# A change to a kernel

A Trainium2 kernel in raw Bass. Each change is traced through the code before it is run; then its result is given, and at the end why.

## The inputs

From the reference program:

~~~python
kernel_name = 'mk_adj_preln_d1_adj_r2_39692c'
_drawn_inputs = setup_inputs
def setup_inputs(seed: int=0):
    np.random.seed(seed)
    _w = jnp.asarray
    def _rec_inputs():
        import jax
        import jax.numpy as jnp
        _gk = jax.random.key(seed)
        x = -0.001547 + 1.001 * jax.random.normal(jax.random.fold_in(_gk, 1), (64, 128, 128), jnp.float32)
        _w = (1.0 + jnp.arange(128, dtype=jnp.float32)) ** (-0.5)
        _w = _w / _w.mean()
        _pij = jnp.clip(0.125 * _w[:, None] * _w[None, :], 0.0, 1.0)
        _a = jax.random.uniform(jax.random.fold_in(_gk, 2), (64, 128, 128)) < _pij
        _a = jnp.logical_or(_a, jnp.swapaxes(_a, -1, -2))
        _a = jnp.logical_or(_a, jnp.eye(128, dtype=bool))
        _af = _a.astype(jnp.float32)
        _af = _af * jax.random.uniform(jax.random.fold_in(_gk, 3), (64, 128, 128), jnp.float32, 0.05, 4.99997)
        adj = _af
        return (x, adj)
    x, adj = _rec_inputs()
    def _L0_gnn_setup():
        import jax, jax.numpy as jnp
        import numpy as np
        B, N, NAB, NF, NG = (8, 128, 128, 128, 64)
        CUTOFF = 5.0
        LN2 = float(np.log(2.0))
        def ssp(x):
            return jax.nn.softplus(x) - LN2
        key = jax.random.key(seed)
        ks = jax.random.split(key, 12)
        r = jax.random.normal(ks[0], (B, N, NAB), dtype=jnp.float32)
        e = jax.random.uniform(ks[1], (B, N, N), dtype=jnp.float32) * CUTOFF
        A = (jax.random.uniform(ks[2], (B, N, N)) < 0.3).astype(jnp.float32)
        s = 0.05
        W1 = jax.random.normal(ks[3], (NF, NG), dtype=jnp.float32) * s
        b1 = jnp.zeros((NF,), jnp.float32)
        W2 = jax.random.normal(ks[4], (NF, NF), dtype=jnp.float32) * s
        b2 = jnp.zeros((NF,), jnp.float32)
        Wa = jax.random.normal(ks[5], (NF, NAB), dtype=jnp.float32) * s
        Wd1 = jax.random.normal(ks[6], (NAB, NF), dtype=jnp.float32) * s
        bd1 = jnp.zeros((NAB,), jnp.float32)
        Wd2 = jax.random.normal(ks[7], (NAB, NAB), dtype=jnp.float32) * s
        bd2 = jnp.zeros((NAB,), jnp.float32)
        return {'r': r, 'e': e, 'A': A, 'W1': W1, 'b1': b1, 'W2': W2, 'b2': b2, 'Wa': Wa, 'Wd1': Wd1, 'bd1': bd1, 'Wd2': Wd2, 'bd2': bd2}
    _L0_gnn_all = _L0_gnn_setup()
    _L0_gnn_in = {k: v for k, v in _L0_gnn_all.items() if k in ('W1', 'b1', 'W2', 'b2', 'Wa', 'Wd1', 'bd1', 'Wd2', 'bd2')}
    del _L0_gnn_all
    return {'x': x, 'adj': adj, 'L0_gnn_W1': _L0_gnn_in['W1'], 'L0_gnn_b1': _L0_gnn_in['b1'], 'L0_gnn_W2': _L0_gnn_in['W2'], 'L0_gnn_b2': _L0_gnn_in['b2'], 'L0_gnn_Wa': _L0_gnn_in['Wa'], 'L0_gnn_Wd1': _L0_gnn_in['Wd1'], 'L0_gnn_bd1': _L0_gnn_in['bd1'], 'L0_gnn_Wd2': _L0_gnn_in['Wd2'], 'L0_gnn_bd2': _L0_gnn_in['bd2']}
def setup_inputs(seed=0):
    import zlib
    import numpy as np
    out = dict(_drawn_inputs(seed))
    spreads = {'L0_gnn_b1': (0.0, 0.1),
     'L0_gnn_b2': (0.0, 0.1),
     'L0_gnn_bd1': (0.0, 0.346),
     'L0_gnn_bd2': (0.0, 0.1)}
    factors = {}
    for name, (base, spread) in spreads.items():
        noise = np.random.default_rng([zlib.crc32(name.encode()), seed]).standard_normal(out[name].shape)
        drawn = base * np.exp(spread * noise) if base else spread * noise
        out[name] = jnp.asarray(drawn.astype(out[name].dtype))
    for name, factor in factors.items():
        out[name] = (out[name] * factor).astype(out[name].dtype)
    return out
~~~

## The kernel

This version passes the check below. Lines that stand in the diff are not repeated here, as marked.

~~~python
import numpy as np
import concourse.bass as bass
from concourse import mybir
from contextlib import ExitStack
B, N, F, M = 64, 128, 128, 64
P = 128
GROUPS = 4
ROWS = N // GROUPS
HALF = GROUPS * N
QUARTERS = 4
QT = 4
TILES = QUARTERS * QT
PAIRS = TILES // 2
CHUNKS = 4
RING = 4
R_RING = 4
CUTOFF = 5.0
OFFSETS = np.arange(M, dtype=np.float32) * np.float32(CUTOFF / (M - 1))
WIDTH = OFFSETS[1] - OFFSETS[0]
# ... lines 20 to 30 stand in the diff
def gnn_kernel(nc, x_t, adj_t, distances, weights, out_t):
    fp32 = mybir.dt.float32
    ALU = mybir.AluOpType
    ACT = mybir.ActivationFunctionType
    AX = mybir.AxisListType.X
    squares = nc.dram_tensor("squares", (B, PAIRS, 2, 2, HALF), fp32, kind="Internal").ap()
    ctx = ExitStack()
    with ctx:
        def sb(name, shape, dt=fp32):
            return ctx.enter_context(nc.sbuf_tensor(name, shape, dt))
        def ps(name, shape):
            return ctx.enter_context(nc.psum_tensor(name, shape, fp32))
        def sem(name):
            return ctx.enter_context(nc.semaphore(name))
        weights_sb = sb("weights_sb", [P, sum(COLUMNS.values())])
        def columns_of(name):
            names = list(COLUMNS)
            first = sum(COLUMNS[other] for other in names[:names.index(name)])
            return weights_sb[:, first:first + COLUMNS[name]]
        offs_col = columns_of("neg_offsets")
        b1_col, bd1_col = columns_of("b1"), columns_of("bd1")
        w1_nat = columns_of("w1")
        w1_sb = columns_of("w1_t")
        ident = columns_of("identity")
        wa_sb, w2_sb = columns_of("wa_t"), columns_of("w2_t")
        wd1_sb, wd2_sb = columns_of("wd1_t"), columns_of("wd2_t")
        b2_all, bd2_all = columns_of("b2"), columns_of("bd2")
        b2_col = sb("b2_col", [P, 1])
        w1_abs = sb("w1_abs", [P, M])
        b1_shift = sb("b1_shift", [P, 1])
        power_col = sb("power_col", [P, 1])
        z_bound = sb("z_bound", [P, 2])
        z_most = sb("z_most", [1, 1])
        z_safe = sb("z_safe", [1, 1], mybir.dt.int32)
        x_sb = sb("x_sb", [P, 2, F])
        adj_sb = sb("adj_sb", [P, 2, N])
        adj_sq = sb("adj_sq", [P, N])
        stats = sb("stats", [P, 6])
        mean_var = sb("mean_var", [P, 2])
        var_eps = sb("var_eps", [P, 1])
# ... lines 71 to 83 stand in the diff
        dist_wide = sb("dist_wide", [P, RING, 2, HALF])
        sq_wide = sb("sq_wide", [P, RING, 2, 2, HALF])
        sq = sb("sq", [P, 2, 2, HALF])
        gauss = sb("gauss", [P, 2, 2, HALF])
        soft = sb("soft", [P, CHUNKS * HALF])
        h = sb("h", [P, 2, CHUNKS, HALF])
        factor = sb("factor", [P, R_RING, 2, HALF])
        product = sb("product", [P, CHUNKS, HALF])
        z_ps = ps("z_ps", [P, CHUNKS, HALF])
        filt_ps = ps("filt_ps", [P, CHUNKS, HALF])
        z_all = z_ps[:, :, :].rearrange("p c e -> p (c e)")
        slot_a, slot_b = z_ps[:, CHUNKS - 1, 0:P], z_ps[:, CHUNKS - 1, P:2 * P]
        first_ps = filt_ps[:, 0, 0:P]
# ... lines 97 to 103 stand in the diff
        bound_row = sem("bound_row")
        flag_set = sem("flag_set")
        adj_squared = sem("adj_squared")
        squares_stored = sem("squares_stored")
        dist_in = [sem(f"dist_in_{k}") for k in range(RING)]
        sq_in = [sem(f"sq_in_{k}") for k in range(RING)]
        sq_done = sem("sq_done")
        gauss_done = sem("gauss_done")
        z_ready = sem("z_ready")
        z_taken = sem("z_taken")
        exp_done = sem("exp_done")
        clamp_done = sem("clamp_done")
        ln_done = sem("ln_done")
        h_done = sem("h_done")
        half_a = sem("half_a")
        half_b = sem("half_b")
        filt_a = sem("filt_a")
        filt_b = sem("filt_b")
# ... lines 122 to 145 stand in the diff
            return 16 * copies * ((PAIRS // RING) * b + p // RING + 1)
        block = ctx.enter_context(nc.Block())
# ... lines 148 to 156 stand in the diff
                    sp.dma_start(dist_wide[u * M:(u + 1) * M, p % RING, :, :],
                                 distances[b, p // 2, u, t:t + 2, :].partition_broadcast(M)).then_inc(dist_in[p % RING], 16)
            def store_squares(b):
                sp.wait_ge(adj_squared, b + 1)
                for k in range(QUARTERS):
                    for u in range(2):
                        rows = adj_sq[(2 * k + u) * 16:(2 * k + u + 1) * 16, :]
                        to = squares[b, 2 * k:2 * k + 2, u, :, :].rearrange("p t (r e) -> p (t r) e", e=N)
                        sp.dma_start(to, rows).then_inc(squares_stored, 16)
# ... lines 166 to 172 stand in the diff
                    if not last or ahead < PAIRS:
                        sp.wait_ge(sq_done, g + 3)
                        load_dist(b + ahead // PAIRS, ahead % PAIRS)
                    if p == 2 and not last:
                        store_squares(b + 1)
                    ahead = p + RING
                    if not last or ahead < PAIRS:
                        if ahead == PAIRS:
# ... lines 181 to 191 stand in the diff
            sp.dma_start(weights_sb[:, :], weights).then_inc(weights_in, 16)
            load_dist(0, 1)
            store_squares(0)
            load_dist(0, 2)
            load_dist(0, 3)
# ... lines 197 to 203 stand in the diff
                load_dist(0, p)
# ... lines 205 to 237 stand in the diff
                pool.wait_ge(filt_taken, TAKEN_CREDIT - 2 * (R_RING - 1) + 2 * t)
# ... lines 239 to 300 stand in the diff
                    if not last:
# ... lines 302 to 323 stand in the diff
                if c == 1:
                    dve.wait_ge(filt_a, A_CREDIT + g + 1)
                else:
                    dve.wait_ge(filt_b, B_CREDIT + 3 * g + (c + 3) // 2)
                dve.wait_ge(factor_done, b * TILES + n + 1)
# ... lines 329 to 338 stand in the diff
                dve.wait_ge(exp_done, g + 1)
                nc.vector.tensor_scalar(soft[:, :], soft[:, :], EXP_CEILING, None, ALU.min).then_inc(clamp_done, 1)
            def softplus(g, buf):
                dve.wait_ge(ln_done, g + 1)
                nc.vector.scalar_tensor_tensor(out=h[:, buf, :, :].rearrange("p c e -> p (c e)"), in0=z_all,
                                               scalar=b1_shift[:, 0:1], in1=soft[:, :],
# ... lines 345 to 379 stand in the diff
            own(nc.vector.scalar_tensor_tensor(out=z_bound[:, 1:2], in0=b1_col[:, :], scalar=-1.0, in1=b1_col[:, :],
                                               op0=ALU.mult, op1=ALU.max))
# ... lines 382 to 416 stand in the diff
                if used is not None:
                    act.wait_ge(gauss_done, used)
                act.wait_ge(dist_in[p % RING], loads_of(b, p, 2))
                nc.scalar.activation(sq[:, p % 2, :, :], dist_wide[:, p % RING, :, :], ACT.Square,
                                     bias=offs_col[:, 0:1]).then_inc(sq_done, 1)
            def gaussians(b, p):
                act.wait_ge(sq_done, PAIRS * b + p + 1)
                nc.scalar.activation(gauss[:, p % 2, :, :], sq[:, p % 2, :, :], ACT.Exp, scale=COEFF).then_inc(gauss_done, 1)
            def exp_z(g, safe_z, read):
                act.wait_ge(z_ready, 2 * g + 2)
                if read is not None:
                    act.wait_ge(h_done, read)
                nc.scalar.activation(soft[:, :], z_all, ACT.Exp,
                                     bias=b1_col[:, 0:1]).then_inc(z_taken if safe_z else exp_done, 1)
            def ln_z(g, buf, safe_z):
                act.wait_ge(filt_a, A_CREDIT - 1 + g)
                act.wait_ge(filt_b, B_CREDIT - 3 + 3 * g)
                if safe_z:
                    act.wait_ge(z_taken, g + 1)
                    nc.scalar.activation(h[:, buf, :, :].rearrange("p c e -> p (c e)"), soft[:, :], ACT.Ln, bias=0.5,
                                         scale=0.5).then_inc(h_done, 1)
                else:
                    act.wait_ge(clamp_done, g + 1)
# ... lines 440 to 450 stand in the diff
                    more = not last or p + 2 < PAIRS
                    over = (p + 2) // PAIRS
                    if more:
                        square(b + over, (p + 2) % PAIRS, g + 1)
                    ln_z(g, p % 2, safe_z)
                    if more:
                        gaussians(b + over, (p + 2) % PAIRS)
                    if p == STEP_EXP:
                        exp_hidden(slots_before(b) + 1)
                    if p == STEP_LN:
                        ln_hidden(b + 1)
                    if not last or p + 1 < PAIRS:
                        exp_z(g + 1, safe_z, g + 1)
            nc.scalar.preload_act_table_set("natural_log_exp_and_others")
            act.wait_ge(cleared, 4)
            act.wait_ge(weights_in, WEIGHTS)
            for p in range(2):
                square(0, p, None)
                gaussians(0, p)
            act.wait_ge(flag_set, 1)
            safe = act.value_load(z_safe[0:1, 0:1], min_val=0, max_val=1)
            with act.If(safe > 0):
                exp_z(0, True, None)
                with act.Fori(0, B - 1) as b:
                    batch(b, False, True)
                batch(B - 1, True, True)
            with act.Else():
                exp_z(0, False, None)
                with act.Fori(0, B - 1) as b:
                    batch(b, False, False)
                batch(B - 1, True, False)
            exp_hidden(slots_before(B - 1) + 3)
            ln_hidden(B + 1)
        @block.tensor
        def _(pe):
            def filter1(buf, c):
                t, u = c // 2, c % 2
                rows = slice(u * M, (u + 1) * M)
                return nc.tensor.matmul(z_ps[:, c, :], w1_sb[rows, :], gauss[rows, buf, t, :], start=True, stop=True)
            def filter2(buf, c, part, first):
                rows = slice(part * M, (part + 1) * M)
# ... lines 492 to 518 stand in the diff
                more = not last or p + 2 < PAIRS
                pe.wait_ge(h_done, g + 1)
                pe.wait_ge(filt_taken, TAKEN_CREDIT - 3 + CHUNKS * g)
                filter2(buf, 0, low, True).then_inc(half_a, 1)
                pe.wait_ge(filt_taken, TAKEN_CREDIT - 2 + CHUNKS * g)
                filter2(buf, 1, high, True).then_inc(half_b, 1)
                pe.wait_ge(filt_taken, TAKEN_CREDIT - 1 + CHUNKS * g)
                filter2(buf, 2, low, True).then_inc(half_a, 1)
                pe.wait_ge(half_a, 3 * g + 1)
                filter2(buf, 0, high, False).then_inc(filt_b, 1)
                pe.wait_ge(half_b, g + 1)
                filter2(buf, 1, low, False).then_inc(filt_a, 1)
                pe.wait_ge(half_a, 3 * g + 2)
# ... lines 532 to 538 stand in the diff
                pe.wait_ge(filt_taken, TAKEN_CREDIT + CHUNKS * g)
                filter2(buf, 3, low, True).then_inc(half_a, 1)
                if more:
                    if p == SLOT_FIRST:
                        pe.wait_ge(slot_done, slots_before(b) + 2 - last)
                    if p == SLOT_SECOND:
                        pe.wait_ge(slot_done, slots_before(b) + 4 - 2 * last)
                    filter1(buf, 3).then_inc(z_ready, 1)
                    filter1(buf, 2).then_inc(z_ready, 1)
                pe.wait_ge(half_a, 3 * g + 3)
# ... lines 549 to 555 stand in the diff
            nc.tensor.matmul(bound_ps, z_bound[:, 0:1], ident[:, :], start=True, stop=True).then_inc(bound_row, 1)
            nc.tensor.transpose(b2_ps, b2_all[:, :], ident[:, :]).then_inc(slot_ready, 1)
            transpose_x(0, first_ps)
            pe.wait_ge(gauss_done, 1)
            filter1(0, 0)
            filter1(0, 1)
            filter1(0, 2).then_inc(z_ready, 1)
            filter1(0, 3).then_inc(z_ready, 1)
            pe.wait_ge(slot_done, 2)
            project(first_ps)
            pe.wait_ge(slot_done, FIRST_SLOTS)
            pe.wait_ge(flag_set, 1)
            pe.wait_ge(z_taken, 1)
            pe.wait_ge(gauss_done, 2)
            filter1(1, 0)
# ... lines 571 to 582 stand in the diff
    from concourse.bass_utils import run_bass_kernel_spmd
    distances = adj.reshape(B, GROUPS, QUARTERS, QT, 2, N).transpose(0, 2, 4, 3, 1, 5).reshape(B, QUARTERS, 2, QT, HALF)
    parts = {
        "neg_offsets": np.tile(-OFFSETS, 2).reshape(P, 1), "b1": L0_gnn_b1.reshape(P, 1), "bd1": L0_gnn_bd1.reshape(P, 1),
        "w1": L0_gnn_W1, "w1_t": np.tile(L0_gnn_W1.T, (2, 1)), "identity": np.eye(P, dtype=np.float32),
        "wa_t": L0_gnn_Wa.T, "w2_t": L0_gnn_W2.T, "wd1_t": L0_gnn_Wd1.T, "wd2_t": L0_gnn_Wd2.T,
        "b2": np.tile(L0_gnn_b2, (P, 1)), "bd2": np.tile(L0_gnn_bd2, (P, 1)),
    }
    arrays = {
        "x_t": x.transpose(1, 0, 2), "adj_t": adj.transpose(2, 0, 1), "distances": distances,
        "weights": np.concatenate([parts[name] for name in COLUMNS], axis=1),
    }
    arrays = {k: np.ascontiguousarray(v) for k, v in arrays.items()}
    nc = bacc.Bacc("TRN2", target_bir_lowering=False, num_devices=1)
    args = [nc.dram_tensor(k, v.shape, mybir.dt.from_np(v.dtype), kind="ExternalInput").ap() for k, v in arrays.items()]
    out_t = nc.dram_tensor("out_t", (P, B, F), mybir.dt.float32, kind="ExternalOutput").ap()
    gnn_kernel(nc, *args, out_t)
    got = run_bass_kernel_spmd(nc, [arrays], core_ids=[0]).results[0]["out_t"]
    return np.ascontiguousarray(got.transpose(1, 0, 2))
~~~

## The check

Each version is built for the chip and then run in the instruction-level simulator with its race detector on. The run must end, and the outputs must be finite and agree with the reference within bounds. A version can fail by a data race, a semaphore race, a deadlock, NaN or inf, wrong values, a read of memory that it has not written, or a refusal by the build. The simulator fills memory that was never written with NaN and refuses most reads of bytes that still belong to an earlier tile.

## Change 1, to the kernel above

~~~diff
--- before.py
+++ after.py
@@ -20,11 +20,12 @@
 COEFF = float(np.float32(-0.5) / (WIDTH * WIDTH))
 LN2 = 0.6931471805599453
 EXP_CEILING = 2.0 ** 60
+HIDDEN_CEILING = 40.0
 SAFE_Z = 40.0
 EPS = 1e-5
 SLOT_FIRST, SLOT_SECOND = 2, 5
-STEP_STATS, STEP_NORM, STEP_SQUARE_A = 0, 1, 1
-STEP_EXP, STEP_CEILING, STEP_LN, STEP_SOFTPLUS = 3, 3, 4, 4
+STEP_STATS, STEP_EXP, STEP_LN = 6, 3, 4
+TILE_X_BD2, TILE_SQUARES, TILE_RSTD, TILE_NORM = 0, 1, 2, 3
 SLOTS = 4
 COLUMNS = {"neg_offsets": 1, "b1": 1, "bd1": 1, "w1": M, "w1_t": F, "identity": P, "wa_t": F, "w2_t": F,
            "wd1_t": F, "wd2_t": F, "b2": F, "bd2": F}
@@ -71,13 +72,13 @@
         rstd = sb("rstd", [P, 1])
         xn = sb("xn", [P, F])
         xnt = sb("xnt", [P, N])
-        rft_next = sb("rft_next", [P, N])
-        rft = sb("rft", [P, N])
-        zeros = sb("zeros", [P, N])
-        x_bd2 = sb("x_bd2", [P, 4, F])
-        y_now = sb("y_now", [P, N])
-        yt = sb("yt", [P, N])
-        zd = sb("zd", [P, N])
+        xc = sb("xc", [P, F])
+        rft = sb("rft", [P, 2, N])
+        x_bd2 = sb("x_bd2", [P, 2, F])
+        yt = sb("yt", [P, 2, N])
+        bd1_over = sb("bd1_over", [P, 1])
+        zd_low = sb("zd_low", [P, N])
+        zd_over = sb("zd_over", [P, N])
         soft_d = sb("soft_d", [P, N])
         hd = sb("hd", [P, N])
         out_sb = sb("out_sb", [P, F])
@@ -97,7 +98,7 @@
         bound_ps = filt_ps[0:1, 1, 0:P]
         b2_ps = filt_ps[:, 2, 0:P]
         weights_in = sem("weights_in")
-        batch_in = sem("batch_in")
+        batch_in = [sem("batch_in_even"), sem("batch_in_odd")]
         cleared = sem("cleared")
         own_step = sem("own_step")
         bound_ready = sem("bound_ready")
@@ -122,24 +123,26 @@
         filt_taken = sem("filt_taken")
         factor_done = sem("factor_done")
         summed = sem("summed")
-        y_ready = sem("y_ready")
-        rft_set = sem("rft_set")
+        x_bd2_done = sem("x_bd2_done")
         slot_ready = sem("slot_ready")
         slot_done = sem("slot_done")
+        stats_done = sem("stats_done")
         mean_done = sem("mean_done")
+        centred = sem("centred")
+        aggregating = sem("aggregating")
         var_ready = sem("var_ready")
         rstd_done = sem("rstd_done")
         xn_done = sem("xn_done")
         soft_d_exp = sem("soft_d_exp")
-        soft_d_cut = sem("soft_d_cut")
-        soft_d_ln = sem("soft_d_ln")
         hd_done = sem("hd_done")
         out_written = sem("out_written")
-        A_CREDIT, B_CREDIT, TAKEN_CREDIT, Y_CREDIT, OUT_CREDIT = 2, 6, 16, 1, 32
+        A_CREDIT, B_CREDIT, TAKEN_CREDIT, SUM_CREDIT, X_CREDIT, OUT_CREDIT = 2, 6, 16, 4, 1, 32
         FIRST_SLOTS = 3
         LOADS = 16 * 2
         WEIGHTS = 16
         STORES = 16 * 2 * QUARTERS
+        def loads_to(b, odd):
+            return LOADS // 2 * (b - odd) + LOADS
         def slots_before(b):
             return FIRST_SLOTS + SLOTS * b
         def loads_of(b, p, copies):
@@ -148,9 +151,9 @@
         @block.sync
         def _(sp):
             def load(b, buf):
-                sp.dma_start(x_sb[:, buf, :], x_t[:, b, :]).then_inc(batch_in, 16)
+                sp.dma_start(x_sb[:, buf, :], x_t[:, b, :]).then_inc(batch_in[buf], 16)
                 flat = distances[b, :, :, :, :].rearrange("k u t (r e) -> (k u t r) e", e=N)
-                sp.dma_start(adj_sb[:, buf, :], flat).then_inc(batch_in, 16)
+                sp.dma_start(adj_sb[:, buf, :], flat).then_inc(batch_in[buf], 16)
             def load_dist(b, p):
                 t = 2 * (p % 2)
                 for u in range(2):
@@ -166,7 +169,7 @@
             def load_squares(b, p):
                 sp.dma_start(sq_wide[:, p % RING, :, :, :],
                              squares[b, p, :, :, :].partition_broadcast(P)).then_inc(sq_in[p % RING], 16)
-            def batch(b, following, last):
+            def batch(b, odd, following, last):
                 for p in range(PAIRS):
                     g = b * PAIRS + p
                     ahead = p + 6
@@ -181,11 +184,10 @@
                             sp.wait_ge(squares_stored, STORES * (b + 2))
                         sp.wait_ge(factor_done, 2 * g + 2)
                         load_squares(b + ahead // PAIRS, ahead % PAIRS)
-                    if p == SLOT_FIRST + 1 and following is not None:
-                        sp.wait_ge(xn_done, b + 1)
+                    if p == 0 and following is not None:
+                        sp.wait_ge(centred, b + 1)
                         sp.wait_ge(adj_squared, b + 1)
-                        sp.wait_ge(rstd_done, b + 1)
-                        load(following, b % 2)
+                        load(following, odd)
             sp.sem_inc(out_written, OUT_CREDIT)
             load_dist(0, 0)
             load(0, 0)
@@ -197,7 +199,7 @@
             sp.wait_ge(squares_stored, STORES)
             for p in range(RING):
                 load_squares(0, p)
-            sp.wait_ge(batch_in, LOADS)
+            sp.wait_ge(batch_in[0], LOADS)
             load(1, 1)
             for p in range(RING, RING + 2):
                 sp.wait_ge(sq_done, p - RING + 1)
@@ -205,33 +207,39 @@
             def store(b, count):
                 sp.wait_ge(slot_done, count)
                 sp.dma_start(out_t[:, b, :], out_sb[:, :]).then_inc(out_written, 16)
-            batch(0, 2, False)
-            with sp.Fori(1, B - 2) as b:
-                batch(b, b + 2, False)
-                store(b - 1, slots_before(b + 1))
-            batch(B - 2, None, False)
+            batch(0, 0, 2, False)
+            batch(1, 1, 3, False)
+            store(0, slots_before(2))
+            with sp.Fori(2, B - 3, 2) as even:
+                for odd in range(2):
+                    batch(even + odd, odd, even + odd + 2, False)
+                    store(even + odd - 1, slots_before(even + odd + 1))
+            batch(B - 2, 0, None, False)
             store(B - 3, slots_before(B - 1))
-            batch(B - 1, None, True)
+            batch(B - 1, 1, None, True)
             store(B - 2, slots_before(B - 1) + 2)
             store(B - 1, slots_before(B - 1) + 4)
             sp.wait_ge(out_written, OUT_CREDIT + 16 * B)
         @block.gpsimd
         def _(pool):
-            def norm_help(b):
-                nc.gpsimd.tensor_tensor(x_bd2[:, b % 4, :], x_sb[:, b % 2, :], bd2_all[:, :], ALU.add)
+            def add_bd2(b, odd):
+                nc.gpsimd.tensor_tensor(x_bd2[:, odd, :], x_sb[:, odd, :], bd2_all[:, :], ALU.add).then_inc(x_bd2_done, 1)
+            def square_adj(b, odd, stored):
+                if stored is not None:
+                    pool.wait_ge(squares_stored, stored)
+                nc.gpsimd.tensor_tensor(adj_sq[:, :], adj_sb[:, odd, :], adj_sb[:, odd, :],
+                                        ALU.mult).then_inc(adj_squared, 1)
+            def centre(b, odd):
                 pool.wait_ge(var_ready, b + 1)
                 nc.gpsimd.tensor_tensor(rstd[:, :], var_eps[:, :], power_col[:, :], ALU.pow).then_inc(rstd_done, 1)
-            def square_adj(b, stored):
-                if stored is not None:
-                    pool.wait_ge(squares_stored, stored)
-                nc.gpsimd.tensor_tensor(adj_sq[:, :], adj_sb[:, b % 2, :], adj_sb[:, b % 2, :],
-                                        ALU.mult).then_inc(adj_squared, 1)
-            def take_rft(b):
-                pool.drain()
-                pool.wait_ge(slot_done, slots_before(b))
-                nc.gpsimd.tensor_tensor(rft[:, :], rft_next[:, :], zeros[:, :], ALU.add).then_inc(rft_set, 1)
-                pool.wait_ge(rft_set, b + 1)
-            def factors(b, n):
+                nc.gpsimd.tensor_tensor(xc[:, :], x_sb[:, odd, :], mean_var[:, 0:1].broadcast_to([P, F]),
+                                        ALU.subtract).then_inc(centred, 1)
+            def normalise(b):
+                pool.wait_ge(rstd_done, b + 1)
+                pool.wait_ge(centred, b + 1)
+                nc.gpsimd.tensor_tensor(xn[:, :], xc[:, :], rstd[:, 0:1].broadcast_to([P, F]),
+                                        ALU.mult).then_inc(xn_done, 1)
+            def factors(b, odd, n):
                 t = b * TILES + n
                 p = n // 2
                 pool.wait_ge(sq_in[p % RING], loads_of(b, p, 1))
@@ -239,62 +247,66 @@
                 nc.gpsimd.tensor_tensor(
                     factor[:, n % R_RING, :, :].rearrange("p u (c j) -> p u c j", c=GROUPS),
                     sq_wide[:, p % RING, :, n % 2, :].rearrange("p u (c j) -> p u c j", c=GROUPS),
-                    rft[:, None, None, :].broadcast_to([P, 2, GROUPS, N]), ALU.mult).then_inc(factor_done, 1)
-            def batch(b, last):
-                take_rft(b)
+                    rft[:, odd, None, None, :].broadcast_to([P, 2, GROUPS, N]), ALU.mult).then_inc(factor_done, 1)
+            def batch(b, odd, last):
+                pool.wait_ge(slot_done, slots_before(b))
                 for n in range(TILES):
-                    factors(b, n)
+                    factors(b, odd, n)
+                    if n == TILE_X_BD2:
+                        add_bd2(b, odd)
                     if last:
                         continue
-                    if n == 2 * STEP_STATS + 1:
-                        pool.wait_ge(batch_in, LOADS * (b + 2))
-                        norm_help(b + 1)
-                    if n == 2 * STEP_SQUARE_A + 1:
-                        square_adj(b + 1, STORES * (b + 1))
-            pool.wait_ge(batch_in, LOADS)
-            square_adj(0, None)
+                    if n == TILE_SQUARES:
+                        pool.wait_ge(batch_in[1 - odd], loads_to(b + 1, 1 - odd))
+                        square_adj(b + 1, 1 - odd, STORES * (b + 1))
+                    if n == TILE_RSTD:
+                        centre(b + 1, 1 - odd)
+                    if n == TILE_NORM:
+                        normalise(b + 1)
+            pool.sem_inc(x_bd2_done, X_CREDIT)
+            pool.sem_inc(xn_done, X_CREDIT)
+            pool.wait_ge(batch_in[0], LOADS)
+            square_adj(0, 0, None)
             pool.wait_ge(weights_in, WEIGHTS)
             pool.wait_ge(cleared, 4)
-            norm_help(0)
-            with pool.Fori(0, B - 1) as b:
-                batch(b, False)
-            batch(B - 1, True)
+            centre(0, 0)
+            normalise(0)
+            with pool.Fori(0, B - 3, 2) as even:
+                for odd in range(2):
+                    batch(even + odd, odd, False)
+            batch(B - 2, 0, False)
+            batch(B - 1, 1, True)
         @block.vector
         def _(dve):
             dve.sem_inc(filt_taken, TAKEN_CREDIT)
-            nc.vector.memset(yt[:, :], 0.0).then_inc(cleared, 1)
-            nc.vector.memset(x_bd2[:, 3, :], 0.0).then_inc(cleared, 1)
-            nc.vector.memset(zeros[:, :], 0.0).then_inc(cleared, 1)
+            dve.sem_inc(summed, SUM_CREDIT)
+            nc.vector.memset(yt[:, :, :], 0.0).then_inc(cleared, 1)
+            nc.vector.memset(x_bd2[:, 1, :], 0.0).then_inc(cleared, 1)
+            nc.vector.memset(hd[:, :], 0.0).then_inc(cleared, 1)
             nc.vector.memset(power_col[:, :], -0.5).then_inc(cleared, 1)
-            def norm_stats(b):
-                nc.vector.bn_stats(stats[:, :], x_sb[:, b % 2, :])
-                dve.drain()
+            def norm_stats(b, odd):
+                nc.vector.bn_stats(stats[:, :], x_sb[:, odd, :]).then_inc(stats_done, 1)
+            def norm_mean(b):
+                dve.wait_ge(stats_done, b + 1)
+                dve.wait_ge(xn_done, X_CREDIT + b)
+                dve.sem_inc(aggregating, 1)
                 nc.vector.bn_aggr(mean_var[:, :], stats[:, :]).then_inc(mean_done, 1)
+            def norm_var(b):
                 dve.wait_ge(mean_done, b + 1)
                 nc.vector.tensor_scalar(var_eps[:, :], mean_var[:, 1:2], EPS, None, ALU.add).then_inc(var_ready, 1)
-            def normalise(b):
-                dve.wait_ge(rstd_done, b + 1)
-                nc.vector.tensor_scalar(xn[:, :], x_sb[:, b % 2, :], mean_var[:, 0:1], rstd[:, 0:1],
-                                        ALU.subtract, ALU.mult).then_inc(xn_done, 1)
             def take_x(src):
                 nc.vector.tensor_scalar(xnt[:, :], src, 0.0, None, ALU.max).then_inc(slot_done, 1)
-            def take_rf(b, src):
-                if b is not None:
-                    dve.wait_ge(rft_set, b)
-                nc.vector.tensor_copy(rft_next[:, :], src).then_inc(slot_done, 1)
+            def take_rf(odd, src):
+                nc.vector.tensor_copy(rft[:, odd, :], src).then_inc(slot_done, 1)
             def take_hidden(src):
-                nc.vector.tensor_scalar(zd[:, :], src, bd1_col[:, 0:1], None, ALU.add).then_inc(slot_done, 1)
-            def cut_hidden(turn):
-                dve.wait_ge(soft_d_exp, turn)
-                nc.vector.tensor_scalar(soft_d[:, :], soft_d[:, :], EXP_CEILING, None, ALU.min).then_inc(soft_d_cut, 1)
-            def softplus_hidden(turn):
-                dve.wait_ge(soft_d_ln, turn)
-                nc.vector.scalar_tensor_tensor(out=hd[:, :], in0=zd[:, :], scalar=-LN2, in1=soft_d[:, :],
-                                               op0=ALU.add, op1=ALU.max).then_inc(hd_done, 1)
-            def take_out(b, src, written):
+                nc.vector.tensor_scalar(zd_over[:, :], src, bd1_over[:, 0:1], 0.0, ALU.add, ALU.max)
+                nc.vector.tensor_scalar(zd_low[:, :], src, bd1_col[:, 0:1], HIDDEN_CEILING, ALU.add,
+                                        ALU.min).then_inc(slot_done, 1)
+            def take_out(b, odd, src, written):
+                dve.wait_ge(x_bd2_done, X_CREDIT + b + 1)
                 dve.wait_ge(out_written, written)
-                nc.vector.tensor_tensor(out_sb[:, :], src, x_bd2[:, b % 4, :], ALU.add).then_inc(slot_done, 1)
-            def slot(b, p, last):
+                nc.vector.tensor_tensor(out_sb[:, :], src, x_bd2[:, odd, :], ALU.add).then_inc(slot_done, 1)
+            def slot(b, odd, p, last):
                 if p == SLOT_FIRST:
                     dve.wait_ge(slot_ready, slots_before(b) + 2 - last)
                     take_hidden(slot_b)
@@ -302,22 +314,9 @@
                         take_x(slot_a)
                 if p == SLOT_SECOND:
                     dve.wait_ge(slot_ready, slots_before(b) + 4 - 2 * last)
-                    take_out(b + 3, slot_b, 16 * b + 16)
+                    take_out(b - 1, 1 - odd, slot_b, 16 * b + 16)
                     if not last:
-                        take_rf(b + 1, slot_a)
-            def take_y(b):
-                dve.wait_ge(summed, CHUNKS * PAIRS * b)
-                nc.vector.tensor_copy(yt[:, :], y_now[:, :]).then_inc(y_ready, 1)
-            def between(b, p, last):
-                if p == STEP_STATS and not last:
-                    dve.wait_ge(batch_in, LOADS * (b + 2))
-                    norm_stats(b + 1)
-                if p == STEP_NORM and not last:
-                    normalise(b + 1)
-                if p == STEP_CEILING:
-                    cut_hidden(b + 1)
-                if p == STEP_SOFTPLUS:
-                    softplus_hidden(b + 1)
+                        take_rf(1 - odd, slot_a)
             def chunk(b, p, c):
                 g = b * PAIRS + p
                 n = 2 * p + c // 2
@@ -329,10 +328,10 @@
                 nc.vector.scalar_tensor_tensor(
                     out=product[:, c, :], in0=filt_ps[:, c, :], scalar=b2_col[:, 0:1],
                     in1=factor[:, n % R_RING, c % 2, :], op0=ALU.add, op1=ALU.mult).then_inc(filt_taken, 1)
-            def add_up(b, p, c):
+            def add_up(b, odd, p, c):
                 first = 2 * (2 * p + c // 2) + c % 2
                 dve.wait_ge(filt_taken, TAKEN_CREDIT + CHUNKS * (b * PAIRS + p) + c + 1)
-                nc.vector.tensor_reduce(y_now[:, first:first + (GROUPS - 1) * ROWS + 1:ROWS],
+                nc.vector.tensor_reduce(yt[:, odd, first:first + (GROUPS - 1) * ROWS + 1:ROWS],
                                         product[:, c, :].rearrange("p (r j) -> p r j", r=GROUPS), AX,
                                         ALU.add).then_inc(summed, 1)
             def clamp(g):
@@ -345,35 +344,48 @@
                                                op0=ALU.add, op1=ALU.max).then_inc(h_done, 1)
                 dve.wait_ge(h_done, g + 1)
                 dve.sem_inc(z_taken, 1)
-            def batch(b, last, safe_z):
-                dve.wait_ge(y_ready, Y_CREDIT + b)
+            def batch(b, odd, ahead, last, safe_z):
                 for p in range(PAIRS):
+                    norm_now = p == STEP_STATS and ahead
                     chunk(b, p, 0)
                     if p > 0:
-                        add_up(b, p - 1, 3)
+                        add_up(b, odd, p - 1, 3)
                     if safe_z:
-                        slot(b, p, last)
+                        slot(b, odd, p, last)
+                    if norm_now:
+                        dve.wait_ge(batch_in[odd], loads_to(b + 2, odd))
+                        norm_stats(b + 2, odd)
                     chunk(b, p, 1)
-                    add_up(b, p, 0)
+                    add_up(b, odd, p, 0)
+                    if norm_now:
+                        norm_mean(b + 2)
                     chunk(b, p, 2)
-                    add_up(b, p, 1)
+                    add_up(b, odd, p, 1)
+                    if norm_now:
+                        norm_var(b + 2)
                     if not safe_z:
                         if not last or p + 1 < PAIRS:
                             clamp(b * PAIRS + p + 1)
                             softplus(b * PAIRS + p + 1, (p + 1) % 2)
-                        slot(b, p, last)
-                    between(b, p, last)
+                        slot(b, odd, p, last)
                     chunk(b, p, 3)
-                    add_up(b, p, 2)
-                add_up(b, PAIRS - 1, 3)
-                take_y(b + 1)
+                    add_up(b, odd, p, 2)
+                add_up(b, odd, PAIRS - 1, 3)
+            def batches(safe_z):
+                with dve.Fori(0, B - 3, 2) as even:
+                    for odd in range(2):
+                        batch(even + odd, odd, True, False, safe_z)
+                batch(B - 2, 0, False, False, safe_z)
+                batch(B - 1, 1, False, True, safe_z)
             steps = [0]
             def own(instruction):
                 steps[0] += 1
                 instruction.then_inc(own_step, 1)
                 dve.wait_ge(own_step, steps[0])
-            dve.wait_ge(batch_in, LOADS)
-            norm_stats(0)
+            dve.wait_ge(batch_in[0], LOADS)
+            norm_stats(0, 0)
+            norm_mean(0)
+            norm_var(0)
             dve.wait_ge(weights_in, WEIGHTS)
             own(nc.vector.scalar_tensor_tensor(out=w1_abs[:, :], in0=w1_nat[:, :], scalar=-1.0, in1=w1_nat[:, :],
                                                op0=ALU.mult, op1=ALU.max))
@@ -382,35 +394,33 @@
             own(nc.vector.tensor_reduce(z_bound[:, 0:1], w1_abs[:, :], AX, ALU.add))
             nc.vector.tensor_tensor(z_bound[:, 0:1], z_bound[:, 0:1], z_bound[:, 1:2], ALU.add).then_inc(bound_ready, 1)
             own(nc.vector.tensor_scalar(b1_shift[:, :], b1_col[:, :], -LN2, None, ALU.add))
+            own(nc.vector.tensor_scalar(bd1_over[:, :], bd1_col[:, :], -HIDDEN_CEILING, None, ALU.add))
             dve.wait_ge(bound_row, 1)
             own(nc.vector.tensor_reduce(z_most[:, :], bound_ps, AX, ALU.max))
             nc.vector.tensor_scalar(z_safe[:, :], z_most[:, :], SAFE_Z, None, ALU.is_le).then_inc(flag_set, 1)
-            normalise(0)
             dve.wait_ge(slot_ready, 1)
             nc.vector.tensor_copy(b2_col[:, :], b2_ps[:, 0:1]).then_inc(slot_done, 1)
             dve.wait_ge(slot_ready, 2)
             take_x(first_ps)
             dve.wait_ge(slot_ready, 3)
-            take_rf(None, first_ps)
+            take_rf(0, first_ps)
+            dve.wait_ge(batch_in[1], LOADS)
+            norm_stats(1, 1)
+            norm_mean(1)
+            norm_var(1)
             dve.wait_ge(slot_done, FIRST_SLOTS)
             dve.wait_ge(flag_set, 1)
             safe = dve.value_load(z_safe[0:1, 0:1], min_val=0, max_val=1)
             with dve.If(safe > 0):
-                with dve.Fori(0, B - 1) as b:
-                    batch(b, False, True)
-                batch(B - 1, True, True)
+                batches(True)
             with dve.Else():
                 clamp(0)
                 softplus(0, 0)
-                with dve.Fori(0, B - 1) as b:
-                    batch(b, False, False)
-                batch(B - 1, True, False)
+                batches(False)
             dve.wait_ge(slot_ready, slots_before(B - 1) + 3)
             take_hidden(slot_b)
-            cut_hidden(B + 1)
-            softplus_hidden(B + 1)
             dve.wait_ge(slot_ready, slots_before(B - 1) + 4)
-            take_out(B - 1, slot_b, 16 * B + 16)
+            take_out(B - 1, 1, slot_b, 16 * B + 16)
         @block.scalar
         def _(act):
             def square(b, p, used):
@@ -440,11 +450,10 @@
                     nc.scalar.activation(soft[:, :], soft[:, :], ACT.Ln, bias=0.5, scale=0.5).then_inc(ln_done, 1)
             def exp_hidden(count):
                 act.wait_ge(slot_done, count)
-                nc.scalar.activation(soft_d[:, :], zd[:, :], ACT.Exp).then_inc(soft_d_exp, 1)
+                nc.scalar.activation(soft_d[:, :], zd_low[:, :], ACT.Exp).then_inc(soft_d_exp, 1)
             def ln_hidden(turn):
-                act.wait_ge(soft_d_cut, turn)
-                nc.scalar.activation(soft_d[:, :], soft_d[:, :], ACT.Ln, bias=0.5,
-                                     scale=0.5).then_inc(soft_d_ln, 1)
+                act.wait_ge(soft_d_exp, turn)
+                nc.scalar.activation(hd[:, :], soft_d[:, :], ACT.Ln, bias=0.5, scale=0.5).then_inc(hd_done, 1)
             def batch(b, last, safe_z):
                 for p in range(PAIRS):
                     g = b * PAIRS + p
@@ -492,27 +501,28 @@
                 return nc.tensor.matmul(filt_ps[:, c, :], w2_sb[rows, :], h[rows, buf, c, :],
                                         start=first, stop=not first)
             def transpose_x(b, to):
-                pe.wait_ge(xn_done, b + 1)
+                pe.wait_ge(xn_done, X_CREDIT + b + 1)
                 nc.tensor.transpose(to, xn[:, :], ident[:, :]).then_inc(slot_ready, 1)
             def project(to):
                 nc.tensor.matmul(to, wa_sb[:, :], xnt[:, :], start=True, stop=True).then_inc(slot_ready, 1)
-            def hidden(turn):
-                pe.wait_ge(y_ready, turn)
-                nc.tensor.matmul(slot_b, wd1_sb[:, :], yt[:, :], start=True, stop=True).then_inc(slot_ready, 1)
+            def hidden(odd, sums):
+                pe.wait_ge(summed, SUM_CREDIT + sums)
+                nc.tensor.matmul(slot_b, wd1_sb[:, :], yt[:, odd, :], start=True, stop=True).then_inc(slot_ready, 1)
             def output(turn):
                 pe.wait_ge(hd_done, turn)
-                nc.tensor.matmul(slot_b, hd[:, :], wd2_sb[:, :], start=True, stop=True).then_inc(slot_ready, 1)
-            def slot(b, p, last):
+                nc.tensor.matmul(slot_b, zd_over[:, :], wd2_sb[:, :], start=True, stop=False)
+                nc.tensor.matmul(slot_b, hd[:, :], wd2_sb[:, :], start=False, stop=True).then_inc(slot_ready, 1)
+            def slot(b, odd, p, last):
                 if p == SLOT_FIRST:
                     if not last:
                         transpose_x(b + 1, slot_a)
-                    hidden(Y_CREDIT + b)
+                    hidden(1 - odd, CHUNKS * PAIRS * b)
                 if p == SLOT_SECOND:
                     if not last:
                         pe.wait_ge(slot_done, slots_before(b) + 2)
                         project(slot_a)
                     output(b + 1)
-            def pair(b, p, last):
+            def pair(b, odd, p, last):
                 g = b * PAIRS + p
                 buf = p % 2
                 low, high = 0, 1
@@ -532,7 +542,7 @@
                 filter2(buf, 2, high, False).then_inc(filt_b, 1)
                 if more:
                     pe.wait_ge(z_taken, g + 2)
-                    slot(b, p, last)
+                    slot(b, odd, p, last)
                     pe.wait_ge(gauss_done, g + 3)
                     filter1(buf, 0)
                     filter1(buf, 1)
@@ -549,7 +559,6 @@
                 filter2(buf, 3, high, False).then_inc(filt_b, 1)
             pe.sem_inc(filt_a, A_CREDIT)
             pe.sem_inc(filt_b, B_CREDIT)
-            pe.sem_inc(y_ready, Y_CREDIT)
             pe.wait_ge(cleared, 4)
             pe.wait_ge(weights_in, WEIGHTS)
             pe.wait_ge(bound_ready, 1)
@@ -571,12 +580,15 @@
             filter1(1, 1)
             filter1(1, 2).then_inc(z_ready, 1)
             filter1(1, 3).then_inc(z_ready, 1)
-            with pe.Fori(0, B - 1) as b:
-                for p in range(PAIRS):
-                    pair(b, p, False)
+            with pe.Fori(0, B - 3, 2) as even:
+                for odd in range(2):
+                    for p in range(PAIRS):
+                        pair(even + odd, odd, p, False)
             for p in range(PAIRS):
-                pair(B - 1, p, True)
-            hidden(Y_CREDIT + B)
+                pair(B - 2, 0, p, False)
+            for p in range(PAIRS):
+                pair(B - 1, 1, p, True)
+            hidden(1, CHUNKS * PAIRS * B)
             output(B + 1)
 def kernel(x, adj, L0_gnn_W1, L0_gnn_b1, L0_gnn_W2, L0_gnn_b2, L0_gnn_Wa, L0_gnn_Wd1, L0_gnn_bd1, L0_gnn_Wd2, L0_gnn_bd2):
     import concourse.bacc as bacc
~~~

### Trace

1. The hunks in order.
   - Constants: `HIDDEN_CEILING`, the `TILE_*` names and a new `STEP_STATS = 6`.
   - Buffers: `xc`, `bd1_over`, `zd_low`, `zd_over`. `rft`, `yt` and `x_bd2` become two deep. `rft_next`, `zeros`, `y_now` and `zd` go.
   - Semaphores: `batch_in` is split in two. `x_bd2_done`, `stats_done`, `centred` and `aggregating` are added. `y_ready`, `rft_set`, `soft_d_cut` and `soft_d_ln` go.
   - SP: the input load moves to p == 0, and its loop takes steps of 2.
   - Pool: takes centring, normalising and bd2, and loses `take_rft`.
   - Vector: statistics run two batches ahead, sums go straight to `yt`, and `take_hidden` is split.
   - Scalar: `ln_hidden` writes `hd`.
   - Tensor: `output` becomes a two-matmul group in `slot_b`.

2. Loops. `Fori(0, B - 3, 2)` has bound 61. The old `Fori(0, B - 1)` followed by batch 63 shows an exclusive end, so even = 0..60 covers batches 0..61, with 62 and 63 unrolled. SP runs 0 and 1, then 2..61, 62, 63. Its stores are 0; then 1..60; then 61, 62, 63, which makes 64 stores. Counts agree.

3. Load counts. `loads_to(b, odd)` is 16*(b-odd)+32: batches 0 and 1 give 32, batches 2 and 3 give 64, and batch 63 gives 16*62+32 = 1024, which is 32 loads of 32. Each buffer has its own semaphore. Its next pair of DMAs starts after `centred` and `adj_squared`, hence after the Vector and Pool waits on the earlier value. Partial counts of two loads cannot mix.

4. Does load(b+2) overwrite `x_sb[:, odd]` before `add_bd2(b, odd)` reads it? `centred >= b+1` is met already in Pool's batch b-1, so it does not protect that read. SP at p = 0 first executes `sp.wait_ge(factor_done, 2 * g + 2)`, which is 16b+2. Pool order is factors 0, add_bd2, factors 1. Each Q7 core starts an instruction only after its share of the previous one, and the completion of factors 1 gathers all eight cores. Reaching 16b+2 therefore includes add_bd2. The guard `ahead = p + RING` = 4 < 8 holds at p = 0 in every batch with a following load. Closed by that wait.

5. Other readers of those bytes. `bn_stats(b)` precedes `var_ready`, which precedes `centre(b)`. `square_adj(b)` is covered by `adj_squared >= b+1`. Both are in order.

6. Normalisation prologue. Vector: `norm_mean(0)` waits `xn_done >= 1`, the Pool credit. Pool's centre(0) and normalise(0) raise `xn_done` to 2. The transpose waits 2. Vector's `norm_mean(1)` waits 1+1 = 2, and its `batch_in[1] >= 32` depends only on SP's squares path, which needs Pool but no later Vector work. No cycle appears here.

7. Middle trip, b = 10. Pool at n = 2 waits `var_ready >= 12`, set by norm_var(11) in Vector batch 9 at p = 6. Pool's normalise(11) at n = 3 gives `xn_done` 13, which norm_mean(12) awaits at p = 6 of batch 10, so `mean_var` and `var_eps` have been read by then. `stats` from batch 11 was consumed before its `mean_done` was waited. PE's transpose_x(11) at p = 2 also waits 13. Pool tile 3 waits `filt_taken >= 16-6+2*163` = 336, which is 16+32*10: only earlier batches' chunks. SP's load of batch 12 in batch 10 feeds the wait at p = 6. No cycle.

8. `xn`, `xc` and `rstd` overwrites. Pool's batch b begins with `slot_done >= slots_before(b)`, behind the earlier transpose and `take_x`. `normalise` waits on both `rstd_done` and `centred`, which covers reads across Pool instructions.

9. `rft`. Vector writes `rft[:, 1-odd]` at p = 5 of batch b, after chunk(b,5,0) waited for `factor_done` 16b+11. All readers from batch b-1 have finished. Pool's batch b+1 waits 3+4(b+1), whose final increment is `take_rf`. With `rft_set` and the drain gone, these two waits carry both directions.

10. `x_bd2`. Batch 0's take_out(-1, 1) reads slot 1, which is memset, and waits `x_bd2_done >= 1`, the credit. add_bd2(1) overwrites slot 1 only after slot_done 7, which includes that take_out. In general take_out(b-1) waits 1+b, matching b additions plus the credit. The final wait is 65 and 64 additions happen.

11. `yt` after removal of `y_ready`. Each batch makes 8*4 = 32 sums into `yt[:, odd]`. Column starts run 0..31 with stride 32 over four groups, so all 128 columns are written. PE in batch b waits 4+32b and reads the other half. For b = 0 this is the zeroed half 1. Vector reuses that half in batch b+1, after its `slot_ready` wait for this hidden matmul. The last wait, 2052, is exactly 64*32+4.

12. Hidden branch memory. `zd_over` carries no increment of its own. The following `zd_low` on the strict-FIFO Vector queue does, and Scalar then PE follow it through `slot_done` and `hd_done`. Next writes to `zd_low`, `zd_over`, `soft_d` and `hd` come after take_out saw `slot_ready` of the output group. The `hd` memset is behind `cleared >= 4`, and there are exactly four such increments.

13. Does the added accumulation lose its first term? `project(slot_a)` is complete as a group. Then `start=True` clears bank 3's bits and writes `slot_b`, and `start=False` adds over the same columns with no matmul between. Both use all 128 rows, so the row-tile hazard that `half_a` guards in `filter2` is absent. Matmuls complete in program order, and only the second increments `slot_ready`. Bank 3's readers are kept away by `z_taken` and `slot_done`, as the unchanged slot positions require.

14. Arithmetic. For z ≤ 40, over = 0 and ln(0.5e^z+0.5) is softplus − ln2. For z > 40, low = 40 gives 40 − ln2 to fp32, and over adds z−40. e^40 is below the earlier 2^60 ceiling. `bd1_over` is bd1−40, written with `own` long before use.

15. Tail counts. slot_done in batch 63 reaches +2, the final take_hidden +3, take_out +4. `exp_hidden(... + 3)`, `ln_hidden(65)`, `output(65)` and the last `out_written` of 32+1024 all match. take_out in batch b waits 16b+16, which is 32 plus b-1 stores: the store of b-2.

16. Legality. Pool operands `mean_var[:, 0:1].broadcast_to` and `rstd[:, 0:1].broadcast_to` are SBUF with a zero free step, and Pool touches no PSUM. SBUF grows by little.

17. Nothing traced is left open. The riskiest new access is the early reload of `x_sb` against `add_bd2`, closed by `sp.wait_ge(factor_done, 2 * g + 2)`. Next is the uncounted `zd_over` write, closed by its FIFO neighbour. The forecast is that this version passes.

Verdict before the run: it passes the check (chance of passing: 82 in 100).

### Result

The version passed the check. It also gave the right result on a Trainium2 chip.

## Why change 1 passed

A near version failed with a semaphore race:

~~~text
SemaphoreRace: DVE (I-1201) waits for semaphore $101 batch_in >= 64, which can be met by SP (I-79) (incremented it to 48), SP (I-80) (incremented it to 64) and also by SP (I-95) (incremented it to 80), SP (I-96) (incremented it to 96): on hardware the wait may pass after either.
~~~

From that version to this one (the hunks that bear on the fault; 6 others are left out):

~~~diff
--- before.py
+++ after.py
@@ -99,5 +99,5 @@
         b2_ps = filt_ps[:, 2, 0:P]
         weights_in = sem("weights_in")
-        batch_in = sem("batch_in")
+        batch_in = [sem("batch_in_even"), sem("batch_in_odd")]
         cleared = sem("cleared")
         own_step = sem("own_step")
@@ -141,4 +142,6 @@
         WEIGHTS = 16
         STORES = 16 * 2 * QUARTERS
+        def loads_to(b, odd):
+            return LOADS // 2 * (b - odd) + LOADS
         def slots_before(b):
             return FIRST_SLOTS + SLOTS * b
@@ -149,7 +152,7 @@
         def _(sp):
             def load(b, buf):
-                sp.dma_start(x_sb[:, buf, :], x_t[:, b, :]).then_inc(batch_in, 16)
+                sp.dma_start(x_sb[:, buf, :], x_t[:, b, :]).then_inc(batch_in[buf], 16)
                 flat = distances[b, :, :, :, :].rearrange("k u t (r e) -> (k u t r) e", e=N)
-                sp.dma_start(adj_sb[:, buf, :], flat).then_inc(batch_in, 16)
+                sp.dma_start(adj_sb[:, buf, :], flat).then_inc(batch_in[buf], 16)
             def load_dist(b, p):
                 t = 2 * (p % 2)
@@ -256,5 +258,5 @@
                         continue
                     if n == TILE_SQUARES:
-                        pool.wait_ge(batch_in, LOADS * (b + 2))
+                        pool.wait_ge(batch_in[1 - odd], loads_to(b + 1, 1 - odd))
                         square_adj(b + 1, 1 - odd, STORES * (b + 1))
                     if n == TILE_RSTD:
@@ -351,5 +354,5 @@
                         slot(b, odd, p, last)
                     if norm_now:
-                        dve.wait_ge(batch_in, LOADS * (b + 3))
+                        dve.wait_ge(batch_in[odd], loads_to(b + 2, odd))
                         norm_stats(b + 2, odd)
                     chunk(b, p, 1)
@@ -402,5 +405,5 @@
             dve.wait_ge(slot_ready, 3)
             take_rf(0, first_ps)
-            dve.wait_ge(batch_in, 2 * LOADS)
+            dve.wait_ge(batch_in[1], LOADS)
             norm_stats(1, 1)
             norm_mean(1)
~~~

The easiest place to break is the counting of input loads. In the near version every load raised one `batch_in` by 32. Vector's prologue wait for load 1, `dve.wait_ge(batch_in, 2 * LOADS)`, is the message's `>= 64`. Increments to 48 and 64 are load 1, and those to 80 and 96 are load 2. The waits that the printed SP code puts before load 2 (`sq_done >= 3`, `factor_done >= 2`, `centred >= 1`, `adj_squared >= 1`) do not depend on load 1 landing or on that Vector wait. Load 2's completions could therefore help fill the count.

Here `batch_in[buf]` separates the parities, and the wait is `dve.wait_ge(batch_in[1], LOADS)`. The next load on that semaphore is load 3, behind `sp.wait_ge(centred, b + 1)` = 2. `centred` reaches 2 only after `var_ready >= 2`, which `norm_var(1)` raises after the Vector wait. Pool's own wait on that value precedes `centre(1)` in its program. The same chain holds for each later load.

The rule comes from the message and from the Trainium skill's DMA page: two DMAs in flight on one semaphore can satisfy a wait before the earlier has landed, so each in-flight slot that is waited for on its own needs its own semaphore.

The trace in hindsight. Step 3 decided it: one semaphore per buffer, with `centred` and `adj_squared` ahead of the next pair. It did not walk the prologue wait for load 1, but its reason covers it. Step 16 is false where it says that SBUF grows: the removed or resized buffers took 1280 fp32 columns per partition and their replacements take 1153, so it shrinks by 127. Step 1 is loose in listing bd2 as newly taken by Pool, since the old `norm_help` already added it there. Neither affects the verdict. These counts hold when recounted: 16*62+32 = 1024, 16-6+2*163 = 336, 64*32+4 = 2052, and 64 stores.

Step 4 correctly found `factor_done >= 16b+2` behind `add_bd2`; this version has no `x_bd2_done` wait on SP. The simulator pass agrees on that access. Step 12 rests on Vector's FIFO order for the uncounted `zd_over` write; the detector accepted it, and the chip run shows a right result without proving the order. `aggregating` was listed but never traced; no printed line waits on it.

To carry over. When loads are issued further ahead on a shared DMA semaphore, check for each wait whether the next load on that semaphore can start before the waiter has passed and before the loads that the wait counts have landed; if it can, the count does not identify the load.
